# A change to a kernel

A Trainium2 kernel in Tile for eight cores. Each change is traced through the code before it is run; then its result is given, and at the end why.

## The inputs

From the reference program:

~~~python
kernel_name = 'mk_hybrid_d1_jaxref_r4_0f58e4'
~~~

The reference program's inputs, by name, type and shape, before any split over the cores:

~~~text
L0_attn_a_x: bfloat16 [32, 512, 256]
L0_attn_a_ln1_g: bfloat16 [256]
L0_attn_a_ln1_b: bfloat16 [256]
L0_attn_a_w_qkv: bfloat16 [256, 768]
L0_attn_a_b_qkv: bfloat16 [768]
L0_attn_a_w_out: bfloat16 [256, 256]
L0_attn_a_b_out: bfloat16 [256]
L0_attn_a_ln2_g: bfloat16 [256]
L0_attn_a_ln2_b: bfloat16 [256]
L0_attn_a_w1: bfloat16 [256, 1024]
L0_attn_a_b1: bfloat16 [1024]
L0_attn_a_w2: bfloat16 [1024, 256]
L0_attn_a_b2: bfloat16 [256]
L0_attn_b_Wq: bfloat16 [256, 256]
L0_attn_b_bq: bfloat16 [256]
L0_attn_b_Wk: bfloat16 [256, 256]
L0_attn_b_bk: bfloat16 [256]
L0_attn_b_Wv: bfloat16 [256, 256]
L0_attn_b_bv: bfloat16 [256]
L0_attn_b_Wo: bfloat16 [256, 256]
L0_attn_b_bo: bfloat16 [256]
L0_ffn_expert_embeddings: bfloat16 [8, 256]
L0_ffn_first_linear: bfloat16 [8, 512, 256]
L0_ffn_second_linear: bfloat16 [8, 256, 512]
~~~

## The kernel

This version passes the check below. Parts that the changes do not touch are left out, as marked.

~~~python
import numpy as np
import ml_dtypes
from concourse import mybir
import concourse.bass as bass
from concourse.ap import dram_disjoint_views
BF = mybir.dt.bfloat16
F32 = mybir.dt.float32
U32 = mybir.dt.uint32
I32 = mybir.dt.int32
ACT = mybir.ActivationFunctionType
ALU = mybir.AluOpType
AX = mybir.AxisListType
# ... lines 13 to 17 left out
def _consts():
    bf = ml_dtypes.bfloat16
    i = np.arange(128)
    ident = np.eye(128, dtype=np.float32).astype(bf)
# ... lines 22 to 25 left out
    cmask = cm.reshape(128, 512).astype(bf)
    al = np.zeros((128, 4, 512), np.float32)
    pos = np.arange(512, dtype=np.float32) - 511.0
    for h in range(16):
        g, a = divmod(h, 4)
        slope = np.float32(1.0) / np.float32(2.0) ** (np.float32(h) / np.float32(16))
        v = (slope * pos).astype(np.float32)
        hi = v.astype(bf).astype(np.float32)
        mid = (v - hi).astype(bf).astype(np.float32)
        lo = (v - hi - mid).astype(bf).astype(np.float32)
        al[32 * a + 16, g] = hi
        al[32 * a + 17, g] = mid
        al[32 * a + 18, g] = lo
    alibi = al.astype(bf)
    hma = np.zeros((128, 8), np.float32)
    for h in range(8):
# ... lines 42 to 51 stand in the diff
    for c in range(8):
        for r in range(8):
            for k in range(2):
                for k2 in range(2):
                    gm[c, k * 16 + r * 2 + k2] = 1.0 if g(r, k2) < g(c, k) else 0.0
# ... lines 57 to 63 stand in the diff
    shp[axis] = n
    return v.broadcast_to(shp)
def kernel(tc, ins, outs):
    nc = tc.nc
    out = outs[0]
    I = {k[3:]: v[tuple(slice(None) for _ in v.shape)] for k, v in ins.items()}
    C = _consts()
    D = {k: nc.inline_tensor(v, "cst_" + k) for k, v in C.items()}
    pid = nc.partition_id()
    from contextlib import ExitStack
    es = ExitStack()
    with es:
        wp = es.enter_context(tc.sbuf_pool(name="wp", bufs=1))
        t1 = es.enter_context(tc.sbuf_pool(name="t1", bufs=1))
        t2 = es.enter_context(tc.sbuf_pool(name="t2", bufs=2))
        t4 = es.enter_context(tc.sbuf_pool(name="t4", bufs=4))
        mo = es.enter_context(tc.sbuf_pool(name="mo", bufs=2))
        t3 = es.enter_context(tc.sbuf_pool(name="t3", bufs=3))
        mo4 = es.enter_context(tc.sbuf_pool(name="mo4", bufs=4))
# ... lines 83 to 85 left out
        def mmt(shape, dt=F32):
            return pmm.tile(shape, dt, name="mm", tag="mm")
        def sct():
            return psc.tile([128, 2, 512], F32, name="sc", tag="sc")
        def act_(shape, dt=F32):
            return pmm.tile(shape, dt, name="ac", tag="mm")
        def pot(shape, dt=F32):
            return ppo.tile(shape, dt, name="po", tag="po")
        xin = t1.tile([128, 16, 256], BF, name="xin", tag="xin")
        engs = [nc.sync, nc.scalar]
        def xload(k):
            off = (pid + 8 * k) if k % 2 == 0 else (8 * k + 7 - pid)
            nc.sync.dma_start(out=xin[:, 4 * k:4 * k + 4, :],
                              in_=I["attn_a_x"][bass.ds(off, 1), :, :].rearrange("a (t p) c -> p (a t) c", p=128))
        def load(name, shape, src, eng=nc.sync, dt=BF):
            t = wp.tile(shape, dt, name=name)
            eng.dma_start(out=t[:], in_=src)
            return t
        xload(0)
        ident = load("ident", [128, 128], D["ident"][:, :], eng=nc.scalar)
        colsb = wp.tile([128, 32], BF, name="colsb")
        nc.vector.memset(colsb[:], 0.0)
        ncol = [0]
        def colload(src, n, eng=nc.scalar):
            c0 = ncol[0]
            ncol[0] += n
            eng.dma_start(out=colsb[:, c0:c0 + n], in_=src.rearrange("(k p) -> p k", p=128))
            return c0
        cols = wp.tile([128, 32], F32, name="cols")
        with nc.allow_non_contiguous_dma(reason="tiny bias columns"):
            c_g1 = colload(I["attn_a_ln1_g"], 2)
            c_b1 = colload(I["attn_a_ln1_b"], 2)
# ... lines 118 to 124 stand in the diff
            xload(3)
            c_g2 = colload(I["attn_a_ln2_g"], 2, nc.sync)
            c_b2 = colload(I["attn_a_ln2_b"], 2, nc.sync)
            c_f1 = colload(I["attn_a_b1"], 8, nc.sync)
            c_bq = ncol[0]
            c_bk = c_bq + 4
            for a in range(4):
                for (c0, nm) in ((c_bq, "attn_b_bq"), (c_bk, "attn_b_bk")):
                    nc.sync.dma_start(out=colsb[32 * a:32 * a + 16, c0:c0 + 4],
                                      in_=I[nm].rearrange("(g a d) -> a d g", g=4, a=4)[a])
            c_bv = c_bk + 4
            nc.sync.dma_start(out=colsb[:, c_bv:c_bv + 2], in_=I["attn_b_bv"].rearrange("(k p) -> p k", p=128))
# ... lines 137 to 143 stand in the diff
        nc.gpsimd.memset(brow[:], 0.0)
        nc.sync.dma_start(out=brow[0:1, 0, :], in_=bc(I["attn_a_b_out"], 1, 0))
        nc.sync.dma_start(out=brow[0:1, 1, :], in_=bc(I["attn_a_b2"], 1, 0))
        nc.sync.dma_start(out=brow[0:1, 2, :], in_=bc(I["attn_b_bo"], 1, 0))
        ones = wp.tile([128, 128], BF, name="ones")
        nc.vector.memset(ones[:], 1.0)
        wo_a = wp.tile([128, 2, 256], BF, name="wo_a")
        for par in range(2):
            nc.sync.dma_start(out=wo_a[:, par, :],
                                in_=I["attn_a_w_out"].rearrange("(hp r d) c -> r hp d c", r=2, d=16)[par])
        w1 = load("w1", [128, 2, 1024], I["attn_a_w1"].rearrange("(k p) n -> p k n", p=128))
        w2 = load("w2", [128, 8, 256], I["attn_a_w2"].rearrange("(k p) n -> p k n", p=128))
        tri = load("tri", [128, 128], D["tri"][:, :])
        embn = load("embn", [8, 256], I["ffn_expert_embeddings"][:, :])
# ... lines 158 to 163 left out
        X = wp.tile([128, 16, 256], F32, name="X")
# ... lines 165 to 170 left out
        SA, SB = 352, 160
        NA, NB = 8 * SA, 8 * SB
        xs = [[nc.dram_tensor("moe_xs%d%d" % (i, j), [n, 256], BF, kind="Internal") for j, n in enumerate((NA, NB))] for i in range(2)]
# ... lines 174 to 187 left out
        def b_consts():
# ... lines 189 to 206 left out
            pb = act_([1, 256])
# ... lines 208 to 249 left out
        def run(*gens):
            for gen in gens:
                for _ in gen:
                    pass
# ... lines 254 to 277 left out
        def transT(src):
            pt = mmt([128, 2, 512], BF)
# ... lines 280 to 283 left out
        def scaled_T(h, gcol, bcol, tag):
            hT = t2.tile([128, 2, 512], BF, name=tag)
            pt = transT(h)
            nc.vector.tensor_scalar(hT[:, 0, :], pt[:, 0, :], cols[:, gcol:gcol + 1], cols[:, bcol:bcol + 1],
                                    op0=ALU.mult, op1=ALU.add)
            nc.scalar.activation(hT[:, 1, :], pt[:, 1, :], ACT.Identity, bias=cols[:, bcol + 1:bcol + 2],
                                 scale=cols[:, gcol + 1:gcol + 2])
# ... lines 291 to 293 left out
        L1 = [St() for _ in range(4)]
        L3 = [St() for _ in range(4)]
        def qb_part(s, u):
            QB = t4.tile([128, 2, 2, 8, 64], BF, name="QB", tag="QB")
            for g in range(2):
# ... lines 299 to 307 stand in the diff
            nc.vector.tensor_mul(v2[:], r1[:], r1[:])
            nc.vector.tensor_mul(v2[:], v2[:], mv[:, :, 1])
            r2 = rsq(v2[:], "b")
            s.rr = mo4.tile([128, 4], F32, name="rr")
            nc.vector.tensor_mul(s.rr[:], r1[:], r2[:])
# ... lines 313 to 321 stand in the diff
            s.KT = KT = t2.tile([128, 2, 576], BF, name="KT")
            nc.gpsimd.memset(KT[:, :, 0:64], 0.0)
            s.qt = t2.tile([128, 2, 512], BF, name="qt1")
            s.QB = []
            yield
            for g in range(2):
                pq = mmt([128, 512])
                for kc in range(2):
                    nc.tensor.matmul(pq[:], wqkv[:, kc, g * 128:(g + 1) * 128], hT[:, kc, :], start=kc == 0, stop=kc == 1)
                nc.scalar.activation(s.qt[:, g, :], pq[:], ACT.Identity, bias=cols[:, c_qk + g:c_qk + g + 1])
                yield
                pk = mmt([128, 512])
# ... lines 334 to 342 left out
            for t in range(0, 4, 2):
                pv = act_([128, 2, 256])
# ... lines 345 to 349 left out
                nc.vector.tensor_tensor(VA[:, t:t + 2, :, 0:16], pv4[:, :, 0], bc(bv4[:, 0], 2, 1), op=ALU.add)
                nc.vector.tensor_tensor(VA[:, t:t + 2, :, 17:33], pv4[:, :, 1], bc(bv4[:, 1], 2, 1), op=ALU.add)
                yield
            nc.sync.dma_start(out=VS[64:128, :], in_=VA[0:64, :])
            nc.sync.dma_start(out=VS[0:64, 1:4], in_=VA[64:128, 0:3])
# ... lines 355 to 375 stand in the diff
                    nc.tensor.matmul(po[:, hp, :], Pt[:, hp // 4, (hp % 4) * 128:(hp % 4) * 128 + 128], V[:, hp, :], start=True, stop=True)
                rc = t2.tile([128, 8], F32, name="rca")
                nc.vector.reciprocal(rc[:], po[:, :, 16])
                nc.vector.tensor_tensor(R[0:64, b], po[0:64, :, 0:16], bc(rc[0:64], 16, 2), op=ALU.mult)
                nc.vector.tensor_tensor(R[64:128, b], po[64:128, :, 17:33], bc(rc[64:128], 16, 2), op=ALU.mult)
# ... lines 381 to 387 stand in the diff
                nc.tensor.transpose(pt[:, b, :], s.R[:, b].rearrange("p h d -> p (h d)"), ident[:])
            OT = t2.tile([128, 2, 512], BF, name="OT")
            nc.vector.tensor_copy(OT[:, 0, :].rearrange("p (b q) -> p b q", q=64), pt[:, :, 0:64])
            nc.scalar.copy(OT[:, 1, :].rearrange("p (b q) -> p b q", q=64), pt[:, :, 64:128])
            yield
            x2 = t1.tile([128, 4, 256], F32, name="x2", tag="x2")
            for t0 in range(0, 4, 2):
                pj = act_([128, 2, 256])
                for u in range(2):
# ... lines 397 to 399 left out
                    nc.tensor.matmul(pj[:, u], ones[:], brow[:, 0, :], start=False, stop=True)
                    nc.vector.scalar_tensor_tensor(x2[:, t, :], x4[:, t, :], s.r1[:, t:t + 1], pj[:, u], op0=ALU.mult, op1=ALU.add)
# ... lines 402 to 411 left out
            for ic in range(8):
                pg = mmt([128, 512])
                for kc in range(2):
                    nc.tensor.matmul(pg[:], w1[:, kc, ic * 128:(ic + 1) * 128], h2T[:, kc, :], start=kc == 0, stop=kc == 1)
                nc.scalar.activation(G[ic // 4][:, ic % 4, :], pg[:], ACT.Gelu, bias=cols[:, c_f1 + ic:c_f1 + ic + 1])
            yield
            for t0 in range(0, 4, 2):
                pf = act_([128, 2, 256])
                for u in range(2):
                    t = t0 + u
                    for ic in range(8):
                        nc.tensor.matmul(pf[:, u], G[ic // 4][:, ic % 4, t * 128:(t + 1) * 128], w2[:, ic, :], start=ic == 0, stop=False)
                    nc.tensor.matmul(pf[:, u], ones[:], brow[:, 1, :], start=False, stop=True)
                    if u == 0:
                        yield
# ... lines 427 to 433 stand in the diff
            r = rsq(mv[:, :, 1], "a")
            h = norm(X4, mv[:, :, 0], r, "a")
            yield
            hT = t2.tile([128, 2, 512], BF, name="hT")
            pt = transT(h)
            nc.scalar.copy(hT[:, 0, :], pt[:, 0, :])
            nc.vector.tensor_copy(hT[:, 1, :], pt[:, 1, :])
            yield
            s.QK = QK = [t4.tile([128, 4, 512], BF, name="QK", tag="QB") for _ in range(2)]
            s.Vb = Vb = t2.tile([128, 4, 16, 17], BF, name="Vb", tag="VA")
            nc.gpsimd.memset(Vb[:, :, :, 16], 1.0)
            wqk, kadd = KQ
            def qk(g):
                pq = mmt([128, 512])
                for kc in range(2):
                    nc.tensor.matmul(pq[:], wqk[:, 0, kc, 4 * g:4 * g + 4, :].rearrange("p h d -> p (h d)"), hT[:, kc, :], start=kc == 0, stop=kc == 1)
                nc.vector.tensor_scalar(QK[0][:, g, :], pq[:], qadd[:, g:g + 1], None, op0=ALU.add)
                pk = mmt([128, 512])
                for kc in range(2):
                    nc.tensor.matmul(pk[:], wqk[:, 1, kc, 4 * g:4 * g + 4, :].rearrange("p h d -> p (h d)"), hT[:, kc, :], start=kc == 0, stop=kc == 1)
                nc.vector.tensor_tensor(QK[1][:, g, :], pk[:], kadd[:, g, :], op=ALU.add)
            qk(0)
            yield
            for t in range(0, 4, 2):
                pv = act_([128, 2, 256])
                for u in range(2):
                    for kc in range(2):
                        nc.tensor.matmul(pv[:, u], hT[:, kc, (t + u) * 128:(t + u + 1) * 128], wv_b[:, kc, :], start=kc == 0, stop=kc == 1)
                nc.vector.tensor_copy(Vb[:, t:t + 2, :, 0:16], pv[:].rearrange("p t (h d) -> p t h d", d=16))
                yield
# ... lines 464 to 479 stand in the diff
                for a in range(4):
                    if a == 2 and g < 3:
# ... lines 482 to 502 stand in the diff
            pt = transT(s.Ob)
            OT = t2.tile([128, 2, 512], BF, name="OT")
            nc.vector.tensor_copy(OT[:], pt[:])
            yield
            bvr = B3[0]
            for t0 in range(0, 4, 2):
                pj = act_([128, 2, 256])
                for u in range(2):
                    t = t0 + u
                    for kc in range(2):
                        nc.tensor.matmul(pj[:, u], OT[:, kc, t * 128:(t + 1) * 128], wo_b[:, kc, :], start=kc == 0, stop=False)
                    nc.tensor.matmul(pj[:, u], ones[:], bvr[:], start=False, stop=True)
                nc.vector.tensor_tensor(X4[:, t0:t0 + 2, :], pj[:], X4[:, t0:t0 + 2, :], op=ALU.add)
                yield
# ... lines 517 to 526 stand in the diff
            M.flb = mo.tile([128, 4], BF, name="flb")
            M.fli = mo.tile([128, 6], I32, name="fli")
            return M
        def route(M, k):
            X4 = X[:, 4 * k:4 * k + 4, :]
            cpy = nc.scalar.copy if M.mi == 0 else nc.vector.tensor_copy
# ... lines 533 to 536 left out
            xn = t1.tile([128, 4, 256], F32, name="xn", tag="xn")
            lo = t1.tile([128, 4, 256], BF, name="lo")
            for t in range(4):
                nc.vector.tensor_scalar(xn[:, t, :], X4[:, t, :], mv[:, t, 0:1], r[:, t:t + 1], op0=ALU.subtract, op1=ALU.mult)
# ... lines 541 to 546 left out
            for src, dst in ((h, hT), (lo, loT)):
                pt = transT(src)
# ... lines 549 to 585 left out
            nc.vector.tensor_tensor(tmp[:], oh[:, 1], pr[:, :, 1:2].broadcast_to([128, 4, 8]), op=ALU.mult)
            nc.vector.tensor_add(wk[:], wk[:], tmp[:])
            on = t2.tile([128, 4, 8], BF, name="on")
            nc.vector.tensor_scalar(on[:], wk[:], 0.0, None, op0=ALU.is_gt)
            yield
            pc = act_([128, 5, 8])
            nc.tensor.matmul(pc[:, 0, :], tri[:], on[:, 0, :], start=True, stop=True)
            for t in range(1, 5):
                for t0 in range(t):
                    nc.tensor.matmul(pc[:, t, :], ones[:], on[:, t0, :], start=t0 == 0, stop=(t == 4 and t0 == 3))
                if t < 4:
                    nc.tensor.matmul(pc[:, t, :], tri[:], on[:, t, :], start=False, stop=True)
            cum = mo4.tile([128, 4, 8], F32, name="cum")
            nc.vector.tensor_copy(cum[:], pc[:, 0:4, :])
# ... lines 600 to 606 stand in the diff
            S = SA if k < 2 else SB
            j = 0 if k < 2 else 1
            lc = mo4.tile([128, 4, 8], F32, name="lc")
            if k == 1:
                nc.vector.tensor_tensor(lc[:], cum[:], bc(M.cnt[:, 0, :], 4, 1), op=ALU.add)
# ... lines 612 to 615 left out
            nc.vector.tensor_tensor(pp[:], oh[:], bc(lc[:], 2, 1), op=ALU.mult)
            ps_ = t2.tile([128, 2, 4], F32, name="ps_")
            nc.vector.tensor_reduce(ps_[:], pp[:], axis=AX.X, op=ALU.add)
            inb = mo4.tile([128, 2, 4], F32, name="inb")
            nc.vector.tensor_scalar(inb[:], ps_[:], float(S), None, op0=ALU.is_le)
# ... lines 621 to 635 left out
        def scatter(M, k):
            S, j, si, h = M.send[k]
            for t in range(4):
                for s in range(2):
                    d = nc.gpsimd.indirect_dma_start(xs[M.mi][j][:, :], bass.IndirectOffsetOnAxis(ap=si[:, s, t:t + 1], axis=0),
                                                     h[:, t, :], None, bounds_check=8 * S - 1, oob_is_err=False)
                    for p in M.sc[j]:
                        tc.declare_no_dep(d.ins, p.ins, reason="each slot row is written by one token only")
                    M.sc[j].append(d)
# ... lines 645 to 647 left out
        def gather_counts(M, src, n, name):
            ev = mo.tile([128, 8, n], F32, name=name)
            with tc.collective(replica_groups=G8, shared_outs=[ev[:]], sems=1) as cc:
                (recv,) = cc.sems
                inc = cc.remote_dma_broadcast_einops(ev[:], src, remote_sem=recv, repeat="R p f -> S p R f")
                cc.wait_inc(recv, inc, acquire=[ev[:]])
            return ev
        def live(M, k, ofs):
            cum, wk = M.cum[k], M.wk[k]
# ... lines 657 to 663 stand in the diff
                nc.vector.tensor_reduce(wsp[:], pp[:], axis=AX.X, op=ALU.add)
                nc.vector.tensor_mul(wsp[:], wsp[:], M.idx[k][1][:])
                M.wsp[k] = wsp
                nc.vector.scalar_tensor_tensor(wk[:], M.lpos[k][:], float(SA if k < 2 else SB), wk[:], op0=ALU.is_gt, op1=ALU.mult)
                fl = t2.tile([128, 1], F32, name="fl")
# ... lines 669 to 674 stand in the diff
            with nc.allow_low_precision(reason="integer counts"):
                nc.vector.tensor_reduce(M.fli[:, 4:5], pf[:], axis=AX.X, op=ALU.add)
        def exchange01(M):
            M.ev = ev = gather_counts(M, M.cnt[:, 0:2, :].rearrange("p k e -> p (k e)"), 16, "ev01")
            yield
            evv = ev[:].rearrange("p r (k e) -> p e (r k)", e=8)
            for k in range(2):
                of8 = t2.tile([128, 8, 16], F32, name="of8")
                nc.vector.tensor_tensor(of8[:], evv, bc(gmt[:, 16 * k:16 * k + 16], 8, 1), op=ALU.mult)
                ofs = t2.tile([128, 8], F32, name="ofs")
# ... lines 685 to 691 stand in the diff
            ev = gather_counts(M, M.cnt[:, 2, :], 8, "ev2")
            yield
            evv = ev[:].rearrange("p r e -> p e r")
            of8 = t2.tile([128, 8, 8], F32, name="of8")
            nc.vector.tensor_tensor(of8[:], evv, bc(gmt[:, 32:40], 8, 1), op=ALU.mult)
            ofs = t2.tile([128, 8], F32, name="ofs")
            nc.vector.tensor_reduce(ofs[:], of8[:], axis=AX.X, op=ALU.add)
            nc.vector.tensor_add(ofs[:], ofs[:], M.tot[:])
            live(M, 2, ofs[:])
            s2 = t2.tile([128, 8], F32, name="s2t")
            nc.vector.tensor_reduce(s2[:], evv, axis=AX.X, op=ALU.add)
            nc.vector.tensor_add(M.tot[:], M.tot[:], s2[:])
            al = t2.tile([128, 1], F32, name="al")
            nc.vector.tensor_reduce(al[:], M.tot[:], axis=AX.X, op=ALU.min)
            nc.vector.tensor_scalar(M.flb[:, 3:4], al[:], CAP, None, op0=ALU.is_lt)
            flags(M)
            yield
        N_X1, N_X2 = 4, 2
        class Expert:
# ... lines 711 to 715 left out
            def load(self):
                S, nt, rem, r0, src = self.S, self.nt, self.rem, self.r0, xs[self.M.mi][self.j]
                xg = t2.tile([128, 3, 256], BF, name="xg", tag="xg")
                nc.sync.dma_start(out=xg[:, 0:nt, :], in_=src[r0:r0 + nt * 128, :].rearrange("(j p) c -> p j c", p=128))
                nc.sync.dma_start(out=xg[0:rem, nt, :], in_=src[r0 + nt * 128:r0 + S, :])
                pt = mmt([128, 2, S], BF)
                for t in range(nt + 1):
                    n = 128 if t < nt else rem
                    for kc in range(2):
                        nc.tensor.transpose(pt[:, kc, t * 128:t * 128 + n], xg[0:n, t, kc * 128:(kc + 1) * 128], ident[0:n, 0:n])
                self.xT = t2.tile([128, 2, S], BF, name="xT", tag="xT")
                nc.vector.tensor_copy(self.xT[:], pt[:])
# ... lines 728 to 753 left out
        def experts(M, j, es_, busy=False):
            E = [Expert(M, j, e, busy) for e in es_]
# ... lines 756 to 767 left out
        def dense(M, k):
            X4 = X[:, 4 * k:4 * k + 4, :]
            h = t2.tile([128, 4, 256], BF, name="hm")
            nc.sync.dma_start(out=h[:], in_=hs[M.mi][k].rearrange("(t p) c -> p t c", p=128))
            hT = t1.tile([128, 2, 512], BF, name="hTm")
            pt = transT(h)
            nc.vector.tensor_copy(hT[:], pt[:])
            with tc.For_i(0, 8) as e:
                HT = t3.tile([128, 4, 512], BF, name="HTr", tag="G")
                for ic in range(4):
                    ph = mmt([128, 512])
                    for kc in range(2):
                        nc.tensor.matmul(ph[:], W1T[:, bass.ds(e, 1), kc, ic * 128:(ic + 1) * 128].rearrange("p a c -> p (a c)"), hT[:, kc, :], start=kc == 0, stop=kc == 1)
                    nc.scalar.activation(HT[:, ic, :], ph[:], ACT.Relu)
                for t in range(4):
                    py = act_([128, 256])
                    for ic in range(4):
                        nc.tensor.matmul(py[:], HT[:, ic, t * 128:(t + 1) * 128], W2T[:, bass.ds(e, 1), ic, :].rearrange("p a c -> p (a c)"), start=ic == 0, stop=ic == 3)
                    wcol = t2.tile([128, 1], F32, name="wcol")
                    nc.vector.tensor_copy(wcol[:], M.wk[k][:, t, bass.ds(e, 1)])
# ... lines 788 to 795 stand in the diff
            ofs = t2.tile([128, 8], F32, name="ofs")
# ... lines 797 to 802 stand in the diff
                for k in range(3):
                    with tc.If(flag(M, k) > 0):
                        dense(M, k)
# ... lines 806 to 815 stand in the diff
            for t in range(4):
                for s in range(2):
                    yg = mo4.tile([128, 256], BF, name="yg")
                    nc.gpsimd.indirect_dma_start(yg[:], None, ys[M.mi][j][:, :], bass.IndirectOffsetOnAxis(ap=gi[:, s, t:t + 1], axis=0))
                    nc.vector.scalar_tensor_tensor(X[:, 4 * k + t, :], yg[:], M.wsp[k][:, s, t:t + 1], X[:, 4 * k + t, :], op0=ALU.mult, op1=ALU.add)
                    yield
        N_C = 8
        def output(k):
            for hf in range(2):
                yo = t2.tile([128, 512], BF, name="yo")
                nc.vector.tensor_copy(yo[:], X[:, 4 * k + 2 * hf:4 * k + 2 * hf + 2, :].rearrange("p t c -> p (t c)"))
                ya = t1.tile([128, 8, 512], BF, name="ya", tag="x2" if hf else "xn")
                with tc.collective(replica_groups=G8, shared_outs=[ya[:]], sems=1) as cc:
                    (recv,) = cc.sems
                    inc = cc.remote_dma_broadcast_einops(ya[:], yo[:], remote_sem=recv, repeat="R p f -> S p R f")
                    cc.wait_inc(recv, inc, acquire=[ya[:]])
                for r in range(8):
                    g = 8 * k + (r if k % 2 == 0 else 7 - r)
                    engs[r % 2].dma_start(out=out[g, 256 * hf:256 * hf + 256, :].rearrange("(t p) c -> p t c", p=128),
                                          in_=ya[:, r, :].rearrange("p (t c) -> p t c", c=256))
                yield
# ... lines 837 to 842 left out
        M = moe_begin(0)
        M2 = moe_begin(1)
        run(pre1(0), front1(0))
        weave(main1(0), 8, [(pre1(1), 1), (front1(1), N_F1)], [(pre1(2), 1), (pre1(3), 1), (late_consts(), 1)] + [(prep_expert(e), 2) for e in range(4)])
        weave(main1(1), 8, [(back1(0), N_B1)], [(front1(2), N_F1)], [(prep_expert(e), 2) for e in range(4, 8)])
        weave(main1(2), 8, [(back1(1), N_B1)], [(front1(3), N_F1)], [(route(M, 0), N_R)])
        weave(main1(3), 8, [(back1(2), N_B1)], [(route(M, 1), N_R)], [(scatter(M, 0), N_S)])
        weave(back1(3), N_B1, [(scatter(M, 1), N_S)], [(exchange01(M), N_X1)], [(route(M, 2), N_R)])
        weave(experts(M, 0, range(8)), 8 * N_E, [(b_consts(), 8)], [(scatter(M, 2), N_S), (exchange2(M), N_X2)])
        rare(M, True)
        weave(experts(M, 1, range(8)), 8 * N_E, [(combine(M, 0), N_C), (front3(0), N_F3)])
        weave(main3(0), 16, [(combine(M, 1), N_C), (front3(1), N_F3)])
        weave(main3(1), 16, [(back3(0), N_B3), (route(M2, 0), N_R), (scatter(M2, 0), N_S)], [(combine(M, 2), N_C), (front3(2), N_F3)])
        weave(main3(2), 16, [(back3(1), N_B3), (route(M2, 1), N_R), (scatter(M2, 1), N_S)], [(front3(3), N_F3)])
        last = main3(3)
        weave(take(last, 3), 3, [(back3(2), N_B3), (route(M2, 2), N_R), (exchange01(M2), N_X1), (exchange2(M2), N_X2)], [(experts(M2, 0, range(8)), 8 * N_E)])
# ... lines 859 to 864 stand in the diff
~~~

## The check

Each version is built for the chip and then run in the instruction-level simulator with its race detector on. The run must end, and the outputs must be finite and agree with the reference within bounds. A version can fail by a data race, a semaphore race, a deadlock, NaN or inf, wrong values, a read of memory that it has not written, or a refusal by the build. The simulator fills memory that was never written with NaN and refuses most reads of bytes that still belong to an earlier tile. Tile gives a tile its slot at its first write; tiles of one tag take their slots in the order in which the code first writes them, while other ready work may be reordered; a deadlock over slots is found when the kernel is built.

## Change 1, to the kernel above

~~~diff
--- before.py
+++ after.py
@@ -42,10 +42,12 @@
         hma[16 * h:16 * h + 16, h] = 0.25
     hmb = np.zeros((128, 4), np.float32)
     qcb = np.zeros((128, 1), np.float32)
+    blk = np.zeros((128, 4), np.float32)
     for a in range(4):
         hmb[32 * a:32 * a + 16, a] = 0.25
         hmb[32 * a + 16:32 * a + 19, a] = 1.0
         qcb[32 * a + 16:32 * a + 19] = 1.0
+        blk[32 * a:32 * a + 16, a] = 1.0
     def g(r, k):
         return 8 * k + (r if k % 2 == 0 else 7 - r)
     gm = np.zeros((8, 48), np.float32)
@@ -57,7 +59,7 @@
             gm[c, 32 + r] = 1.0 if g(r, 2) < g(c, 2) else 0.0
             gm[c, 40 + r] = 1.0 if g(r, 3) < g(c, 3) else 0.0
     return dict(ident=ident, tri=tri, cmask=cmask, alibi=alibi, gm=gm,
-                small=np.concatenate([hma, hmb, qcb], 1))
+                small=np.concatenate([hma, hmb, qcb, blk], 1))
 def bc(ap, n, axis):
     v = ap.unsqueeze(axis)
     shp = list(v.shape)
@@ -118,7 +120,7 @@
             c_qk = colload(I["attn_a_b_qkv"][0:512], 4)
             wqkv = load("wqkv", [128, 2, 768], I["attn_a_w_qkv"].rearrange("(k p) n -> p k n", p=128), eng=nc.sync)
             nc.vector.tensor_copy(cols[:, 0:8], colsb[:, 0:8])
-            small = load("small", [128, 13], D["small"][:, :], dt=F32, eng=nc.scalar)
+            small = load("small", [128, 17], D["small"][:, :], dt=F32, eng=nc.scalar)
             cmask = load("cmask", [128, 512], D["cmask"][:, :], eng=nc.scalar)
             xload(1)
             xload(2)
@@ -137,7 +139,16 @@
             nc.vector.tensor_copy(cols[:, 8:32], colsb[:, 8:32])
         hmq = wp.tile([128, 8, 64], BF, name="hmq")
         nc.vector.tensor_copy(hmq[:], bc(small[:, 0:8], 64, 2))
-        hma, hmb, qcb = small[:, 0:8], small[:, 8:12], small[:, 12:13]
+        hmb, qcb = small[:, 8:12], small[:, 12:13]
+        blk = wp.tile([128, 4], BF, name="blk")
+        nc.vector.tensor_copy(blk[:], small[:, 13:17])
+        hma = wp.tile([128, 8], BF, name="hma")
+        nc.vector.tensor_copy(hma[:], small[:, 0:8])
+        gfl = wp.tile([128, 8], F32, name="gfl")
+        nc.vector.memset(gfl[:], 0.0)
+        hfc = wp.tile([128, 2], F32, name="hfc")
+        nc.vector.memset(hfc[:], 0.5)
+        gfi = wp.tile([128, 2], I32, name="gfi")
         bva = wp.tile([128, 256], BF, name="bva")
         nc.sync.dma_start(out=bva[:], in_=bc(I["attn_a_b_qkv"][512:768], 128, 0))
         brow = wp.tile([128, 3, 256], BF, name="brow")
@@ -299,9 +310,9 @@
                 q4 = s.qt[:, g, u * 128:u * 128 + 128].rearrange("p (b q) -> p b q", q=64)
                 (nc.gpsimd if g else nc.vector).tensor_tensor(QB[:, g], bc(q4, 8, 2), hmq[:].unsqueeze(1).broadcast_to([128, 2, 8, 64]), op=ALU.mult)
             s.QB.append(QB)
-        def pre1(k):
+        def pre1(k, x=None):
             s = L1[k]
-            x4 = xin[:, 4 * k:4 * k + 4, :]
+            s.x4 = x4 = xin[:, 4 * k:4 * k + 4, :] if x is None else x
             s.mv = mv = stats(x4, "a1")
             s.r1 = r1 = rsq(mv[:, :, 1], "a1")
             v2 = t2.tile([128, 4], F32, name="v2")
@@ -313,9 +324,9 @@
             s.nmr = mo4.tile([128, 4], F32, name="nmr")
             nc.vector.scalar_tensor_tensor(s.nmr[:], mv[:, :, 0], -1.0, r1[:], op0=ALU.mult, op1=ALU.mult)
             yield
-        def front1(k):
+        def front1(k, safe=False):
             s = L1[k]
-            x4 = xin[:, 4 * k:4 * k + 4, :]
+            x4 = s.x4
             h = norm(x4, s.mv[:, :, 0], s.rr, "a")
             yield
             hT = scaled_T(h, c_g1, c_b1, "hT")
@@ -355,21 +366,68 @@
             qb_part(s, 0)
             qb_part(s, 1)
             yield
-        N_F1 = 9
-        def main1(k):
+            if not safe:
+                guard1(k)
+            yield
+        N_F1 = 10
+        def guard1(k):
+            s = L1[k]
+            mx = t2.tile([128, 2, 2], F32, name="mx1")
+            nc.vector.tensor_reduce(mx[:, 0, :], s.qt[:], axis=AX.X, op=ALU.max, apply_absolute_value=True)
+            nc.vector.tensor_reduce(mx[:, 1, :], s.KT[:, :, 64:576], axis=AX.X, op=ALU.max, apply_absolute_value=True)
+            w = t2.tile([128, 2], F32, name="w1g")
+            nc.vector.scalar_tensor_tensor(w[:], mx[:, 0, :], 1.02, mx[:, 1, :], op0=ALU.mult, op1=ALU.mult)
+            wb = t2.tile([128, 2, 8], BF, name="wb1")
+            for g in range(2):
+                nc.vector.tensor_scalar(wb[:, g, :], hma[:], w[:, g:g + 1], None, op0=ALU.mult)
+            pb = act_([128, 16])
+            nc.tensor.matmul(pb[:], ones[:], wb[:].rearrange("p g h -> p (g h)"), start=True, stop=True)
+            bm = t2.tile([128, 1], F32, name="bm1")
+            nc.vector.tensor_reduce(bm[:], pb[:], axis=AX.X, op=ALU.max)
+            nc.vector.tensor_scalar(gfl[:, k:k + 1], bm[:], 70.0, None, op0=ALU.is_gt)
+            nc.vector.tensor_scalar(bm[:], bm[:], 1.0 / 70.0, 1.0, op0=ALU.mult, op1=ALU.max)
+            s.sc = mo4.tile([128, 1], F32, name="sc1")
+            nc.vector.reciprocal(s.sc[:], bm[:])
+        def cmaskT():
+            pt = mmt([64, 128], BF)
+            nc.tensor.transpose(pt[:], cmask[:, 0:64], ident[:])
+            mT = t2.tile([64, 128], BF, name="mT")
+            nc.vector.tensor_copy(mT[:], pt[:])
+            return mT
+        def safe1(s, b, QB, Pt, mT):
+            for g in range(2):
+                S = sct()[0:64, :, :].rearrange("p j (h c) -> p (j h) c", c=128)
+                for h in range(8):
+                    nc.tensor.matmul(S[:, h, :], QB[:, g, b % 2, h, :], s.KT[:, g, b * 64:b * 64 + 128], start=True, stop=True)
+                Z = t1.tile([128, 8, 128], F32, name="Z", tag="xn")
+                nc.vector.tensor_tensor(Z[0:64], S, bc(mT[:], 8, 1), op=ALU.add)
+                m = t2.tile([128, 8], F32, name="m1s")
+                nc.vector.tensor_reduce(m[0:64, :], Z[0:64], axis=AX.X, op=ALU.max)
+                nc.vector.tensor_tensor(Z[0:64], Z[0:64], bc(m[0:64, :], 128, 2), op=ALU.subtract)
+                E = t1.tile([128, 8, 128], BF, name="E1", tag="x2")
+                nc.scalar.activation(E[0:64], Z[0:64], ACT.Exp)
+                pt = mmt([128, 8, 64], BF)
+                for h in range(8):
+                    nc.tensor.transpose(pt[:, h, :], E[0:64, h, :], ident[0:64, 0:64])
+                nc.vector.tensor_copy(Pt[:, g, :], pt[:].rearrange("p h q -> p (h q)"))
+        def main1(k, safe=False):
             s = L1[k]
             s.R = R = t2.tile([128, 8, 8, 16], BF, name="Ra")
+            mT = cmaskT() if safe else None
             for b in range(8):
                 if b in (0, 2):
                     qb_part(s, 2 + b // 2)
                 QB = s.QB[b // 2]
-                S = sct()
-                for g in range(2):
-                    nc.tensor.matmul(S[:, g, :], ident[:], cmask[:], start=True, stop=False)
-                    nc.tensor.matmul(S[:, g, :], s.KT[:, g, b * 64:b * 64 + 128], QB[:, g, b % 2].rearrange("p h q -> p (h q)"),
-                                     start=False, stop=True)
                 Pt = t2.tile([128, 2, 512], BF, name="Pt", tag="P")
-                nc.scalar.activation(Pt[:], S[:], ACT.Exp)
+                if safe:
+                    safe1(s, b, QB, Pt, mT)
+                else:
+                    S = sct()
+                    for g in range(2):
+                        nc.tensor.matmul(S[:, g, :], ident[:], cmask[:], start=True, stop=False)
+                        nc.tensor.matmul(S[:, g, :], s.KT[:, g, b * 64:b * 64 + 128], QB[:, g, b % 2].rearrange("p h q -> p (h q)"),
+                                         start=False, stop=True)
+                    nc.scalar.activation(Pt[:], S[:], ACT.Exp, scale=s.sc[:, 0:1])
                 po = pot([128, 8, 33])
                 V = s.VS[:, b // 2] if b % 2 == 0 else s.VA[:, b // 2]
                 for hp in range(8):
@@ -381,7 +439,7 @@
                 yield
         def back1(k):
             s = L1[k]
-            x4 = xin[:, 4 * k:4 * k + 4, :]
+            x4 = s.x4
             X4 = X[:, 4 * k:4 * k + 4, :]
             pt = mmt([128, 8, 128], BF)
             for b in range(8):
@@ -427,7 +485,7 @@
                 nc.vector.tensor_tensor(X4[:, t0:t0 + 2, :], pf[:], X4[:, t0:t0 + 2, :], op=ALU.add)
                 yield
         N_B1 = 10
-        def front3(k):
+        def front3(k, safe=False):
             s = L3[k]
             X4 = X[:, 4 * k:4 * k + 4, :]
             mv = stats(X4, "a")
@@ -464,16 +522,61 @@
             for g in range(1, 4):
                 qk(g)
                 yield
-        N_F3 = 8
+            if not safe:
+                yield from guard3(s)
+        N_F3 = 11
+        def guard3(s):
+            sq = t1.tile([128, 2, 4, 512], BF, name="sq", tag="x2")
+            nr = t2.tile([128, 2, 16], BF, name="nr")
+            for i in range(2):
+                nc.gpsimd.tensor_tensor(sq[:, i], s.QK[i][:], s.QK[i][:], op=ALU.mult)
+            yield
+            for i in range(2):
+                pn = act_([128, 4, 16])
+                for g in range(4):
+                    for t in range(4):
+                        nc.tensor.matmul(pn[:, t, 4 * g:4 * g + 4], sq[:, i, g, t * 128:(t + 1) * 128], blk[:], start=True, stop=True)
+                nc.vector.tensor_reduce(nr[:, i, :], pn[:].rearrange("p t h -> p h t"), axis=AX.X, op=ALU.max)
+            yield
+            pt = mmt([16, 2, 128], BF)
+            for i in range(2):
+                nc.tensor.transpose(pt[:, i, :], nr[:, i, :], ident[:])
+            nx = t2.tile([16, 2], F32, name="nx")
+            nc.vector.tensor_reduce(nx[:], pt[:], axis=AX.X, op=ALU.max)
+            pw = t2.tile([16, 2], F32, name="pw")
+            nc.gpsimd.tensor_tensor(pw[:], nx[:], hfc[0:16, :], op=ALU.pow)
+            nc.vector.scalar_tensor_tensor(pw[:, 0:1], pw[:, 0:1], -0.255, pw[:, 1:2], op0=ALU.mult, op1=ALU.mult)
+            dg = t2.tile([16, 16], BF, name="dg")
+            nc.vector.tensor_scalar(pw[:, 0:1], pw[:, 0:1], 70.0, None, op0=ALU.add)
+            nc.vector.tensor_scalar(dg[:], ident[0:16, 0:16], pw[:, 0:1], None, op0=ALU.mult)
+            pm = act_([128, 16])
+            nc.tensor.matmul(pm[:], ones[0:16, :], dg[:], start=True, stop=True)
+            s.nm = t2.tile([128, 16], F32, name="nm")
+            nc.vector.tensor_copy(s.nm[:], pm[:])
+            yield
         def mask3(s, g):
             QM = t3.tile([128, 4, 512], BF, name="QM", tag="G")
             for a in range(4):
                 nc.vector.tensor_scalar(QM[:, a, :], s.QK[0][:, g, :], hmb[:, a:a + 1], None, op0=ALU.mult)
             s.QM.append(QM)
-        def main3(k):
+        def safe3(s, g, a, QM, Pt):
+            for q in range(4):
+                S = mmt([128, 512])
+                nc.tensor.matmul(S[:], QM[:, a, q * 128:(q + 1) * 128], s.QK[1][:, g, :], start=True, stop=True)
+                m = t2.tile([128, 1], F32, name="m3s")
+                nc.vector.tensor_reduce(m[:], S[:], axis=AX.X, op=ALU.max)
+                nc.vector.tensor_scalar(m[:], m[:], -1.0, None, op0=ALU.mult)
+                E = t1.tile([128, 512], BF, name="E3", tag="x2")
+                nc.scalar.activation(E[:], S[:], ACT.Exp, bias=m[:, 0:1])
+                pt = mmt([128, 4, 128], BF)
+                for kt in range(4):
+                    nc.tensor.transpose(pt[:, kt, :], E[:, kt * 128:(kt + 1) * 128], ident[:])
+                nc.vector.tensor_copy(Pt[:, :, q * 128:(q + 1) * 128], pt[:])
+        def main3(k, safe=False):
             s = L3[k]
             s.Ob = Ob = t2.tile([128, 4, 256], BF, name="Ob", tag="VS")
             s.QM = []
+            rs = t2.tile([128, 4, 4, 4], F32, name="rs")
             mask3(s, 0)
             for g in range(4):
                 po = pot([128, 4, 4, 17])
@@ -482,21 +585,28 @@
                         mask3(s, g + 1)
                     QM = s.QM[g]
                     Pt = t2.tile([128, 4, 512], BF, name="Pb", tag="P")
-                    for c in range(2):
+                    if safe:
+                        safe3(s, g, a, QM, Pt)
+                    for c in range(0 if safe else 2):
                         S = sct()
                         for j in range(2):
                             kt = 2 * c + j
                             nc.tensor.matmul(S[:, j, :], s.QK[1][:, g, kt * 128:(kt + 1) * 128], QM[:, a, :], start=True, stop=True)
-                        nc.scalar.activation(Pt[:, 2 * c:2 * c + 2, :], S[:], ACT.Exp)
+                        nc.scalar.activation(Pt[:, 2 * c:2 * c + 2, :], S[:], ACT.Exp, bias=s.nm[:, 4 * g + a:4 * g + a + 1])
                     for q in range(4):
                         for kt in range(4):
                             nc.tensor.matmul(po[:, q, a, :], Pt[:, kt, q * 128:(q + 1) * 128], s.Vb[:, kt, 4 * g + a, :], start=kt == 0, stop=kt == 3)
                     yield
                 rc = t2.tile([128, 4, 4], F32, name="rcb")
-                nc.vector.reciprocal(rc[:], po[:, :, :, 16])
+                nc.vector.tensor_scalar(rs[:, g], po[:, :, :, 16], 1e-30, None, op0=ALU.max)
+                nc.vector.reciprocal(rc[:], rs[:, g])
                 for q in range(4):
                     nc.vector.tensor_tensor(Ob[:, q, 64 * g:64 * g + 64].rearrange("p (a d) -> p a d", d=16), po[:, q, :, 0:16],
                                             bc(rc[:, q, :], 16, 2), op=ALU.mult)
+            if not safe:
+                lo = t2.tile([128, 1], F32, name="rlo")
+                nc.vector.tensor_reduce(lo[:], rs[:].rearrange("p g q a -> p (g q a)"), axis=AX.X, op=ALU.min)
+                nc.vector.tensor_scalar(gfl[:, 4 + k:5 + k], lo[:], 1e-25, None, op0=ALU.is_lt)
         def back3(k):
             s = L3[k]
             X4 = X[:, 4 * k:4 * k + 4, :]
@@ -517,10 +627,11 @@
         N_B3 = 3
         class Moe:
             pass
-        def moe_begin(mi):
+        def moe_begin(mi, plain=False):
             M = Moe()
+            M.plain = plain
             M.mi = mi
-            M.cnt = mo.tile([128, 4, 8], F32, name="cnt")
+            M.cnt = (t1 if plain else mo).tile([128, 4, 8], F32, name="cntp" if plain else "cnt")
             M.wk, M.cum, M.idx, M.oh, M.lpos, M.send = ([None] * 4 for _ in range(6))
             M.wsp = [None] * 4
             M.sc = [[], []]
@@ -600,7 +711,7 @@
             nc.vector.tensor_copy(M.cnt[:, k, :], pc[:, 4, :])
             M.wk[k], M.cum[k], M.oh[k] = wk, cum, oh
             yield
-            if k == 3:
+            if k == 3 or M.plain:
                 return
             yield from slots(M, k, h, cum, oh, ixf, onp)
         def slots(M, k, h, cum, oh, ixf, onp):
@@ -657,7 +768,7 @@
             nc.vector.tensor_tensor(cum[:], cum[:], bc(ofs, 4, 1), op=ALU.add)
             nc.vector.tensor_scalar(cum[:], cum[:], CAP, None, op0=ALU.is_le)
             nc.vector.tensor_tensor(wk[:], wk[:], cum[:], op=ALU.mult)
-            if k < 3:
+            if k < 3 and not M.plain:
                 pp = t2.tile([128, 2, 4, 8], F32, name="pp")
                 nc.vector.tensor_tensor(pp[:], M.oh[k][:], bc(wk[:], 2, 1), op=ALU.mult)
                 wsp = mo4.tile([128, 2, 4], F32, name="wsp")
@@ -669,6 +780,8 @@
                 nc.vector.tensor_reduce(fl[:], wk[:].rearrange("p t e -> p (t e)"), axis=AX.X, op=ALU.max)
                 nc.vector.tensor_scalar(M.flb[:, k:k + 1], fl[:], 0.0, None, op0=ALU.is_gt)
         def flags(M):
+            if M.plain:
+                return
             pf = act_([128, 4])
             nc.tensor.matmul(pf[:], ones[:], M.flb[:], start=True, stop=True)
             nc.vector.tensor_copy(M.fli[:, 0:4], pf[:])
@@ -685,7 +798,7 @@
                 nc.vector.tensor_reduce(ofs[:], of8[:], axis=AX.X, op=ALU.add)
                 live(M, k, ofs[:])
                 yield
-            M.tot = mo.tile([128, 8], F32, name="tot")
+            M.tot = (t1 if M.plain else mo).tile([128, 8], F32, name="totp" if M.plain else "tot")
             nc.vector.tensor_reduce(M.tot[:], evv, axis=AX.X, op=ALU.add)
             yield
         def exchange2(M):
@@ -788,8 +901,9 @@
                     nc.vector.scalar_tensor_tensor(X4[:, t, :], py[:], wcol[:], X4[:, t, :], op0=ALU.mult, op1=ALU.add)
         def flag(M, c):
             return nc.values_load(M.fli[0:1, c:c + 1], min_val=0, max_val=512, skip_runtime_bounds_check_because="sum of at most four counts of at most 128")
-        def alive3(M):
-            run(route(M, 3))
+        def gflag(c):
+            return nc.values_load(gfi[0:1, c:c + 1], min_val=0, max_val=1024, skip_runtime_bounds_check_because="sum of two counts of at most 128")
+        def last_live(M):
             ev = gather_counts(M, M.cnt[:, 3, :], 8, "ev2")
             of8 = t2.tile([128, 8, 8], F32, name="of8")
             nc.vector.tensor_tensor(of8[:], ev[:].rearrange("p r e -> p e r"), bc(gmt[:, 40:48], 8, 1), op=ALU.mult)
@@ -797,6 +911,9 @@
             nc.vector.tensor_reduce(ofs[:], of8[:], axis=AX.X, op=ALU.add)
             nc.vector.tensor_add(ofs[:], ofs[:], M.tot[:])
             live(M, 3, ofs[:])
+        def alive3(M):
+            run(route(M, 3))
+            last_live(M)
             dense(M, 3)
         def rare(M, with3):
             with tc.If(flag(M, 4) > 0):
@@ -806,10 +923,42 @@
                 if with3:
                     with tc.If(flag(M, 3) > 0):
                         alive3(M)
-        def rare3(M):
-            with tc.If(flag(M, 3) > 0):
-                alive3(M)
-                run(output(3))
+        def exchange_guard(M):
+            ev = gather_counts(M, gfl[:], 8, "evg")
+            yield
+            gs = t2.tile([128, 1], F32, name="gs")
+            nc.vector.tensor_reduce(gs[:], ev[:].rearrange("p r f -> p (r f)"), axis=AX.X, op=ALU.add)
+            gb = t2.tile([128, 1], BF, name="gb")
+            nc.vector.tensor_scalar(gb[:], gs[:], 0.0, None, op0=ALU.is_gt)
+            pf = act_([128, 1])
+            nc.tensor.matmul(pf[:], ones[:], gb[:], start=True, stop=True)
+            nc.vector.tensor_copy(gfi[:, 0:1], pf[:])
+            nc.vector.tensor_tensor(gfi[:, 1:2], pf[:], M.fli[:, 3:4], op=ALU.add)
+            yield
+        def redo():
+            for k in range(4):
+                xk = t2.tile([128, 4, 256], BF, name="xk", tag="xg")
+                off = (pid + 8 * k) if k % 2 == 0 else (8 * k + 7 - pid)
+                nc.sync.dma_start(out=xk[:], in_=I["attn_a_x"][bass.ds(off, 1), :, :].rearrange("a (t p) c -> p (a t) c", p=128))
+                run(pre1(k, xk[:]), front1(k, True), main1(k, True), back1(k))
+            for mi in range(2):
+                M = moe_begin(mi, True)
+                run(*[route(M, k) for k in range(4)])
+                run(exchange01(M), exchange2(M))
+                last_live(M)
+                for k in range(4):
+                    dense(M, k)
+                if mi == 0:
+                    for k in range(4):
+                        run(front3(k, True), main3(k, True), back3(k))
+            run(*[output(k) for k in range(4)])
+        def last_stage(M):
+            with tc.If(gflag(1) > 0):
+                with tc.If(flag(M, 3) > 0):
+                    alive3(M)
+                    run(output(3))
+                with tc.If(gflag(0) > 0):
+                    redo()
         def combine(M, k):
             gi = M.idx[k][0]
             j = 0 if k < 2 else 1
@@ -859,6 +1008,6 @@
         rare(M2, False)
         weave(take(last, 6), 6, [(combine(M2, 0), N_C), (output(0), N_O), (combine(M2, 1), N_C), (output(1), N_O)], [(scatter(M2, 2), N_S)])
         weave(take(last, 20), 7, [(experts(M2, 1, range(8)), 8 * N_E), (combine(M2, 2), N_C)])
-        run(back3(3))
+        run(exchange_guard(M2), back3(3))
         run(output(2), output(3))
-        rare3(M2)
+        last_stage(M2)
~~~

### Trace

1. Hunks in order.
   - `_consts`: `blk` joins `small`, so 8+4+1+4 = 17 columns.
   - `small` load widened to [128, 17].
   - New wp tiles `blk`, `hma` (BF), `gfl`, `hfc`, `gfi`.
   - `pre1`/`front1`: `s.x4`, a `safe` flag, one more yield.
   - `guard1`: mm-tag PSUM, `gfl[:, k]`, `s.sc`.
   - `cmaskT`, `safe1`, `main1`: tags xn, x2, mm, sc.
   - `back1`: reads `s.x4`.
   - `guard3`: `sq` on t1 tag x2, `nr`, `nx`, `pw`, `dg`, `s.nm`.
   - `safe3`, `main3`: `rs`, bias `s.nm`, `gfl[:, 4+k]`.
   - MoE: `plain`, tags cntp and totp.
   - Tail: `last_live`, `exchange_guard`, `redo`, `last_stage`.

2. Constants. Slices are 0:8, 8:12, 12:13, 13:17, and the concatenation order is hma, hmb, qcb, blk. `hmq` still reads `small[:, 0:8]`. `gfl` is memset to 0 over all eight columns and `hfc` to 0.5 before use. `gfi` has no memset: column 0 comes from `tensor_copy(gfi[:, 0:1], pf[:])` and column 1 from the add with `M.fli[:, 3:4]`. Only those columns are loaded, so every byte read has a writer.

3. `s.x4`: does any reader come before its `pre1`? `run(pre1(0), front1(0))` is sequential. `pre1(1)` precedes `front1(1)` in one list. `pre1(2)` and `pre1(3)` run in the weave before `front1(2)`. Each `back1(k)` comes later still. Set in time.

4. `guard1` by shape. `s.qt` [128, 2, 512] reduces to [128, 2], as does KT 64:576. `wb` is [128, 2, 8], and the ones matmul gives [128, 16] in one bank. Head h sums its 16 rows times 0.25, a bound on |score| with a 1.02 margin. The maximum is at least the zero floor; `bm` becomes max(bm/70, 1), so its reciprocal is at most 1 and finite. `s.sc` is on mo4: k = 0..3 take four slots, and `main1(k)` reads it after `front1(k)`. With bm ≤ 70 the scale is exactly 1 and the old result stands; above that the flag is set and the scaled exponent stays near 70.

5. `guard3`: does `sq` on the one-slot tag x2 block anything? It is written in one trip and read after a yield, so another x2 tile first written between them would cycle. Visible users of x2 are `x2` in `back1`, `ya` with hf = 1 in `output`, E1 and E3. All `back1` work ends before `front3(0)`, and `output(0)` starts in the weave after `front3(3)` ends. Woven partners of `front3` are experts, `combine`, `main3`, `back3`, `route`, `scatter`; `route` takes xn and lo in its printed lines. Some expert lines are left out and cannot be read. Size: 2·4·512·2 = 8192 B, equal to `ya` (8·512·2). No cycle in the printed code.

6. `guard3` values. `pn` [128, 4, 16] gets 16 independent start/stop matmuls per operand i; nothing accumulates, so repeated clearing of bits in the bank is harmless, as the Trainium skill's PSUM page describes for groups that do not add. Column 4g+a holds |q|² for that head over rows 0–15. The max over t and the transpose give [16, 128] per i, then `nx` [16, 2]. `pw` is the square root through `hfc`, on GpSimd with SBUF operands only. Then −0.255·|q||k| + 70 goes onto a diagonal, and ones[0:16] spreads it so `nm[:, 4g+a]` matches `main3`'s index. The bf16 rounding of the norms is small beside 0.255 against 0.25.

7. Can the shift overflow? Score ≤ 0.25·|q||k| plus a non-positive alibi term, so the exponent is at most about 70: e^70 ≈ 2.5e30, times 512 keys ≈ 1.3e33, under fp32 and bf16 limits. Its reciprocal is about 1e-33, still a normal number. The same shift divides out of `Ob`. A sum that underflows is lifted to 1e-30 and flagged by `is_lt` 1e-25. Finite.

8. `s.nm` on two slots: `nm(2)` is first written in the weave of `main3(1)`, after `main3(0)` read `nm(0)`. `nm(3)` comes with `main3(2)`. Slots suffice. `rs` trips g = 0..3 each write `rs[:, g]` before the reduce, so all 64 values are written. The tail after the sixteenth yield runs in `take(last, 20)`: 16−3−6 = 7 yields remain.

9. Yield counts: `front1` gains one and N_F1 is 10; `guard3` has three and N_F3 goes 8 to 11.

10. Legality. The `nr` reduction writes BF with op max, outside any `allow_low_precision`. The printed guarded reduction is an int add; a max rounds once and accumulates no sum. The builder's exact test is not printed, so this remains a doubt and not a finding. `pow` on GpSimd is not described by the Trainium skill either. GpSimd takes no PSUM operand in the new lines. VectorE's two-tensor operations with PSUM have one PSUM input each: Z from S and `mT`, `gfi` from `pf` and `fli`.

11. `exchange_guard` sends all of `gfl` through the existing collective helper. Every core receives all eight rows; the ones matmul sums over partitions, so every core holds the same `gfi`, and collectives inside the If are entered by all or none. Bounds: 128 + 128 ≤ 1024.

12. `redo`, built in any case. xk on tag xg: 4·256·2 = 2048 B, two slots, one block at a time. QB: two tiles in `front1`, two in `main1`, four slots. `safe1`: S is [64, 8, 128] over two banks, the Z/E slots pass serially, and transposes give [128, 64] per head, matching Pt's (h q) order. `mT` from `cmask[:, 0:64]` is query by key. `safe3` gives keys on partitions, as `main3` reads them. The plain MoE writes `cntp` columns 0..3, then `live` for 0..3, then `dense`. `M.fli` is never written or read there, since `flags` returns at once. Whether weights of the first phase stay resident depends on left-out lines of `b_consts`.

13. In `redo`, `ya` again takes xn and x2 after Z and E; ordering is by Tile locally and by the collective's entry for peers. `out` is rewritten after the earlier stores, tracked like the old `output(3)` in its If.

14. Space: growth is roughly 3 KiB per partition (rs, evg and mT 512 B each, the rest small); the total cannot be formed.

15. No printed line yields a fault. The riskiest new access is `sq` in the single x2 slot held across a yield, closed by `back1` ending before and `output` starting after every `front3`. Remaining doubts are the BF max reduction, `pow` on GpSimd, space, and the left-out `b_consts`. The forecast is a pass, with a build refusal the likeliest alternative.

Verdict before the run: it passes the check (chance of passing: 68 in 100).

### Result

The version passed the check.

## Why change 1 passed

A near version deadlocked:

~~~text
concourse.bass_interp.DeadlockException: Deadlock detected!
Tile cnt_11812 (needed by I-8651, BassTileConditionalBlock from kernel.py::960) is waiting for a slot of tag 'cnt' (without tag= or offset=, a tile's tag is its name) of pool 'mo' (bufs=2); only 1 of that tag's slots is held (by cnt_211), but this control-flow block can't start until as many are free as its body uses.
If the tiles on a line above must be live at the same time, raise bufs= for their tag or give some of them another tag.
Core 0 deadlocked waiting for tile slot cnt_11812 (space=SB, bytes=16384, tag=Some("cnt_mo_114")) in instruction I-8651
~~~

From that version to this one:

~~~diff
--- before.py
+++ after.py
@@ -632,5 +632,5 @@
             M.plain = plain
             M.mi = mi
-            M.cnt = mo.tile([128, 4, 8], F32, name="cnt")
+            M.cnt = (t1 if plain else mo).tile([128, 4, 8], F32, name="cntp" if plain else "cnt")
             M.wk, M.cum, M.idx, M.oh, M.lpos, M.send = ([None] * 4 for _ in range(6))
             M.wsp = [None] * 4
@@ -799,5 +799,5 @@
                 live(M, k, ofs[:])
                 yield
-            M.tot = mo.tile([128, 8], F32, name="tot")
+            M.tot = (t1 if M.plain else mo).tile([128, 8], F32, name="totp" if M.plain else "tot")
             nc.vector.tensor_reduce(M.tot[:], evv, axis=AX.X, op=ALU.add)
             yield
~~~

The easiest place to break is the slot demand of the block at the end. The message names line 960, which by the hunk header is the inner `with tc.If(gflag(0) > 0):`, nested in `with tc.If(gflag(1) > 0):`. It contains `redo()`, which calls `moe_begin(mi, True)` twice, so the block traces new `cnt` and `tot` tiles. The rule comes from the message: a control-flow block "can't start until as many are free as its body uses".

In the near version both came from `mo`, which has two slots per tag. The message names the holder, `cnt_211`. The count of `moe_begin(0)` has its last use in `rare(M, True)`, long before, so the outer count still in use here is M2's, from `moe_begin(1)`. It is still held when the inner block must start, because `alive3(M)` inside the enclosing `with tc.If(gflag(1) > 0):`, which is scheduled as one unit, writes and reads it: `route(M, 3)` copies into `M.cnt[:, k, :]` and `last_live` sends `M.cnt[:, 3, :]`. The body of the inner block uses two `cnt` tiles of its own, one for each `moe_begin(mi, True)`, and so needs both slots. With one of the two held this way, the required number never comes free, and the build stops at `cnt_11812`.

The passing version takes `(t1 if plain else mo).tile(... name="cntp" if plain else "cnt")`, so the redo's counts live under a separate one-slot tag with no holder outside the block. The two trips of `for mi in range(2)` use it one after the other. `M.tot` is kept across the block in the same way, since `last_live` adds `M.tot[:]`, and `totp` separates it likewise.

On a chip. No chip run of this version is shown, and a pass in the simulator leaves that open.

The trace in hindsight. The forecast was right, but the risk that the near version shows was not examined: step 12 mentions `cntp` only as columns written, and never asks which outer tiles stay held when the If block starts. Step 15 names `sq` in slot x2 as riskiest, which is a different tag from `cnt`. Step 5 is too strong where it says that another x2 tile first written between the write and the reads of `sq` "would cycle": the reads take no data from that tile, and where the slot order of another tag does not put them behind work on it, ready work may be reordered ahead of its first write. The figures of step 14 hold: `rs`, `evg` and `mT` each take two slots of 256 B, and `xk`, `Z`, `E1` and `sq` share existing tags that are at least as large, so they add nothing. The pass settles the doubts on the BF max reduction, `pow` on GpSimd, and space for the build. The left-out `b_consts` lines stay unread.

To carry over. When a conditional block reruns code that allocates tiles, count for each tag the slots its body uses against those held by outer tiles that its body does not use but a block around it still uses; a tag of its own for the rerun removes that conflict.
